# A change to a kernel

A Trainium2 kernel in raw Bass. Each change is traced through the code before it is run; then its result is given, and at the end why.

## The inputs

From the reference program:

~~~python
kernel_name = 'mk_flamingo_gated_d1_seqx_r4_252ca5'
~~~

The reference program's inputs, by name, type and shape:

~~~text
x: float32 [16, 100, 512]
ctx_2048: float32 [16, 361, 512]
g_xattn: float32 [1]
g_ffn: float32 [1]
L0_xattn_Wq: float32 [512, 512]
L0_xattn_Wk: float32 [512, 512]
L0_xattn_Wv: float32 [512, 512]
L0_ffn_router_w: float32 [8, 512]
L0_ffn_w_gate_up: float32 [8, 512, 2048]
L0_ffn_w_down: float32 [8, 1024, 512]
L0_ffn_shared_gate_up: float32 [512, 2048]
L0_ffn_shared_down: float32 [1024, 512]
~~~

## The kernel

This version passes the check below. Parts that the changes do not touch are left out, as marked.

~~~python
from contextlib import ExitStack
import concourse.bass as bass
from concourse import mybir
F32 = mybir.dt.float32
F32R = mybir.dt.float32r
F16 = mybir.dt.float16
I32 = mybir.dt.int32
U32 = mybir.dt.uint32
ALU = mybir.AluOpType
ACT = mybir.ActivationFunctionType
AX = mybir.AxisListType
MULT, ADD, SUB = ALU.mult, ALU.add, ALU.subtract
P = 128
# ... lines 14 to 29 stand in the diff
KF = FQ // P
SLOTS = 2 * P
NT = SLOTS // P
ROUTE_V = 19
ROUTE_STEPS = 15
class Waits:
    def __init__(self, engine):
        self.engine, self.seen = engine, {}
    def wait_ge(self, sem, value):
        if value > self.seen.get(sem.name, 0):
            self.engine.wait_ge(sem, value)
            self.seen[sem.name] = value
class Kernel:
    pass
def carver(arena):
    offset = 0
    def carve(rows, shape, dt):
        nonlocal offset
        count = 1
        for n in shape:
            count *= n
        words = -(-count * mybir.dt.size(dt) // 4)
        view = arena[0:rows, offset:offset + words]
        offset += words
        assert offset <= arena.shape[1]
        if dt != arena.dtype:
            view = view.bitcast(dt)[:, 0:count]
        if len(shape) == 1:
            return view
        names = " ".join("abcd"[:len(shape)])
        return view.rearrange(f"p ({names}) -> p {names}", **dict(zip("abcd", shape)))
    return carve
def lay_out(k, nc, stack):
    def sem(name):
        return stack.enter_context(nc.semaphore(name))
    def sb(name, shape, dt, scope=stack):
        return scope.enter_context(nc.sbuf_tensor(name, shape, dt))
    k.bank = [stack.enter_context(nc.psum_tensor(f"bank{i}", [P, 512], F32)) for i in range(8)]
    N, B, D, KD, H = k.N, k.B, k.D, k.KD, k.H
    k.ident32 = sb("ident32", [P, P], F32)
    k.ident16 = sb("ident16", [P, P], F16)
    k.gates = sb("gates", [P, 2], F32)
    k.x_all = sb("x_all", [N, B, D], F32)
    k.ln_raw = sb("ln_raw", [N, B, 6], F32)
    k.ln_mv = sb("ln_mv", [N, B, 2], F32)
    k.ln_var = sb("ln_var", [N, B], F32)
# ... lines 76 to 82 stand in the diff
        def buf(name, shape, dt):
# ... lines 84 to 90 stand in the diff
        k.k_raw = carve(P, [k.NMT, D], F32)
        k.q_raw = carve(N, [D], F32)
        k.sumsq = [buf(f"sumsq{i}", [P, k.NMT + 1, H], F32) for i in range(2)]
        k.rms = [buf(f"rms{i}", [P, k.NMT + 1, H], F32) for i in range(2)]
        k.rms_tmp = buf("rms_tmp", [P, k.NMT + 1, H], F32)
        k.normed = [buf(f"normed{i}", [P, D], F32) for i in range(2)]
# ... lines 97 to 107 stand in the diff
    carve_r, carve = carver(arena_r), carver(arena)
    def late(name, shape, dt):
        return sb(name, shape, dt)
    k.w_raw = [carve(P, [PART], F32) for _ in range(2)]
# ... lines 112 to 114 left out
    k.rows = [carve(P, [D], F32) for _ in range(4)]
# ... lines 116 to 131 left out
    k.before = carve(N, [N], F16)
# ... lines 133 to 137 left out
    k.list_ids = carve(P, [E, NT], I32)
    k.w_raw += [late(f"w_raw{i}", [P, PART], F32) for i in range(2, 4)]
    k.xnT += [[late(f"xnT_{p}{c}", [P, KD, CW], F32R) for p in ("hi", "lo")] for c in range(2, NCH)]
    k.w_split += [[[late(f"w{n}{s}_{p}", [P, PART], F32R) for p in ("hi", "lo")]
# ... lines 142 to 165 stand in the diff
        sem(n) for n in ("scored", "exped", "weighted", "outs_cleared", "outs_taken", "out_turned",
                         "finish_v", "x1_made"))
    k.moe_constants, k.router_zero, k.router_turned, k.router_high, k.router_low = (
        sem(n) for n in ("moe_constants", "router_zero", "router_turned", "router_high", "router_low"))
    k.rt_normal, k.rt_turned, k.rt_high, k.rt_low, k.rt_small = (
        sem(n) for n in ("rt_normal", "rt_turned", "rt_high", "rt_low", "rt_small"))
    k.logits_made, k.logits_copied, k.logits_turned, k.gate_tanh, k.ranked, k.xs_made = (
        sem(n) for n in ("logits_made", "logits_copied", "logits_turned", "gate_tanh", "ranked", "xs_made"))
    k.counts_made, k.sweeps_v = (sem(n) for n in ("counts_made", "sweeps_v"))
    k.shared_down, k.x2_made, k.y_cleared = (sem(n) for n in ("shared_down", "x2_made", "y_cleared"))
    k.first = sweep_semaphores(sem, "first", it0=16, u0=4)
    k.again = sweep_semaphores(sem, "again", it0=0, u0=0)
class Sweep:
    pass
def sweep_semaphores(sem, name, it0, u0):
    r = Sweep()
    r.name, r.it0, r.u0 = name, it0, u0
    r.w_in = [sem(f"{name}_w_in{i}") for i in range(4)]
    r.w_high, r.w_low = sem(f"{name}_w_high"), sem(f"{name}_w_low")
    r.gu, r.silu, r.mult = sem(f"{name}_gu"), sem(f"{name}_silu"), sem(f"{name}_mult")
    r.h_high, r.h_low, r.routed_down = (sem(f"{name}_{n}") for n in ("h_high", "h_low", "routed_down"))
    r.ids_in = sem(f"{name}_ids_in")
    r.rows_in = [sem(f"{name}_rows_in{i}") for i in range(4)]
    r.xt_turned, r.xt_high, r.xt_low = (sem(f"{name}_{n}") for n in ("xt_turned", "xt_high", "xt_low"))
    r.residual_in = [sem(f"{name}_residual_in{i}") for i in range(NT)]
    r.y_added = sem(f"{name}_y_added")
    r.y_out = [sem(f"{name}_y_out{i}") for i in range(NT)]
    return r
def windows(k, s):
    return [(it, s - 24 * it) for it in (s // 24 - 1, s // 24, s // 24 + 1) if -2 <= it < k.B]
def unit_at(k, s):
    return (s // 24, s % 24 // 3, s % 3) if 0 <= s < 24 * k.B else None
def turn_order(k):
# ... lines 199 to 205 stand in the diff
    return order, {name: n for n, name in enumerate(order)}
def bank_of_turn(k, name):
    return (k.turn_place[name] + 1) % 2
def projection_end(i):
    return (12 * i + 11) * 24 // 84
def taken_slot(i):
    return max(projection_end(i) + 1, PACK_SLOTS[0] + 1) if i == 1 else projection_end(i) + 1
# ... lines 213 to 232 stand in the diff
            if 0 <= it + 1 < k.B:
                for t in range(4):
                    for half in range(2):
# ... lines 236 to 243 left out
                        pe_weighted_values(k, PE, w, it, g)
        if s == 354:
            pe_turn_router(k, PE, w)
# ... lines 247 to 284 stand in the diff
    t = i // 2
    rows, j, (a, c) = k.rows_of(t), m // 3, PAIR[m % 3]
# ... lines 287 to 296 stand in the diff
                w.wait_ge(k.v_copied, 3 * b_ + i_ // 2 + 1)
            else:
                w.wait_ge(k.squared, 4 * b_ + i_ // 2 + 1)
# ... lines 300 to 302 left out
def pe_turn_pack(k, PE, w, b, t, half):
    rows, pack = (P, k.k_pack[t]) if t < k.NMT else (k.N, k.q_pack)
# ... lines 305 to 308 left out
    wait_turn_bank(k, w, ("pack", b, t, half))
    pairs = k.H // 4
    psum = turned_pack(k, b, t, half)
    for a in range(pairs):
        pair = pairs * half + a
        turned = PE.transpose(psum[:, a, 0:rows], pack[0:rows, 2 * pair:2 * pair + 2, :].rearrange("p a c -> p (a c)"),
                              k.ident16[0:rows, 0:rows])
    turned.then_inc(k.pack_turned, 1)
def turned_pack(k, b, t, half):
    bank = k.bank[bank_of_turn(k, ("pack", b, t, half))]
# ... lines 319 to 328 left out
def pe_weighted_values(k, PE, w, b, g):
    n = 8 * b + g
    w.wait_ge(k.outs_cleared, 2)
# ... lines 332 to 341 left out
def pe_turn_outputs(k, PE, w, b, z):
    w.wait_ge(k.outs_taken, 8 * b + 4 * z + 4)
    wait_turn_bank(k, w, ("out", b, z))
    bank = k.bank[bank_of_turn(k, ("out", b, z))]
    for j in range(4):
        turned = PE.transpose(bank[0:k.N, P * j:P * j + P], k.outT[z][:, j, :], k.ident32[:])
    turned.then_inc(k.out_turned, 1)
def act_attention(k):
# ... lines 350 to 363 stand in the diff
        for it, i in windows(k, s):
            if it + 2 < k.B:
                for t in range(4):
# ... lines 367 to 388 left out
            act_route(k, A, w, 0, s - 355)
        if 355 + ROUTE_STEPS <= s < 355 + ROUTE_STEPS + 2:
# ... lines 391 to 420 stand in the diff
    i = 2 * t + 1 if t < k.NMT else 6
    rows = k.rows_of(t)
    dst = k.k_raw[0:rows, t, :] if t < k.NMT else k.q_raw
    psum = projection_bank(k, b, i)[0:rows, :]
    n = 4 * b + t
    w.wait_ge(k.projected, 7 * b + i + 1)
    w.wait_ge(k.scaled, n - 3)
    A.activation(dst, psum, ACT.Copy).then_inc(k.raw_copied, 1)
    w.wait_ge(k.summed, n)
    A.activation(k.square[0:rows, :], psum, ACT.Square).then_inc(k.squared, 1)
def act_copy_values(k, A, w, b, t):
    m = k.rows_of(t)
    psum = projection_bank(k, b, 2 * t)[0:m, :].rearrange("p (h d) -> p h d", d=HD)
    w.wait_ge(k.projected, 7 * b + 2 * t + 1)
    w.wait_ge(k.weighted, 8 * (b - 2))
    A.activation(k.values[b % 3][0:m, t, :, 0:HD], psum, ACT.Copy).then_inc(k.v_copied, 1)
# ... lines 437 to 442 left out
def act_pack_high(k, A, w, b, t):
    rows, _, pack, (first, second), _ = pack_views(k, t)
    wide = pack[0:rows, :, first:second + HD].rearrange("p h (s d) -> p h s d", d=HD)[:, :, ::(second - first) // HD, :]
    w.wait_ge(k.scaled, 4 * b + t + 1)
    w.wait_ge(k.pack_turned, 8 * (b - 1) + 2 * t + 2)
    A.activation(wide, normed_view(k, t).unsqueeze(2).to_broadcast([rows, k.H, 2, HD]), ACT.Copy).then_inc(k.pack_high, 1)
def act_copy_pack(k, A, w, b, t, half):
    psum = turned_pack(k, b, t, half)
# ... lines 451 to 456 stand in the diff
        for z in range(2):
            rows = slice(k.HROW * z, k.HROW * z + k.HROW)
# ... lines 459 to 461 left out
def act_exp(k, A, w, s):
# ... lines 463 to 466 left out
    A.activation(k.probs[n % 2][:, t],
                 k.bank[4 + s % 2][:, 0:GH * k.N].rearrange("p (h n) -> p h n", h=GH),
                 ACT.Exp, scale=float(HD) ** -0.5).then_inc(k.exped, 1)
def act_take_outputs(k, A, w, b, g):
# ... lines 471 to 473 left out
    A.activation(k.outT[z][:, g % 4, :], k.bank[6 + g % 2][:, 0:k.N], ACT.Copy).then_inc(k.outs_taken, 1)
def dve_attention(k):
# ... lines 476 to 493 stand in the diff
                    if i == SRC_SLOTS[t] + 2:
                        dve_source_low(k, V, w, it + 2, t)
                if i == SRC_SLOTS[3] - 2:
                    dve_normalise_x(k, V, w, it + 2)
                for n in range(7):
                    if i == taken_slot(n) + 1:
# ... lines 500 to 510 stand in the diff
                        dve_scale(k, V, w, it + 1, t)
                    if it + 1 == 0 and i == PACK_SLOTS[t] + 2:
# ... lines 513 to 526 left out
            dve_part_low(k, k.first, V, w, s - 355 - ROUTE_STEPS)
    return w
# ... lines 529 to 591 stand in the diff
    else:
        w.wait_ge(k.pack_low_v, n - 1)
    V.tensor_tensor(normed_view(k, t), src[0:rows].rearrange("p (h d) -> p h d", d=HD),
                    k.rms[b % 2][0:rows, t, :].unsqueeze(2).to_broadcast([rows, k.H, HD]), MULT).then_inc(k.scaled, 1)
def pack_low(k, engine, t):
    rows, _, pack, (first, _), low = pack_views(k, t)
    return engine.tensor_tensor(pack[0:rows, :, low:low + HD], normed_view(k, t), pack[0:rows, :, first:first + HD], SUB)
def dve_finish(k, V, w, b, z, step):
# ... lines 600 to 612 stand in the diff
        w.wait_ge(k.gates_ready, 1)
        w.wait_ge(k.finish_v, 2 * n + 2)
        V.scalar_tensor_tensor(out=xb, in0=o, scalar=k.gates[0:k.N, 0:1], in1=xb, op0=MULT, op1=ADD).then_inc(k.x1_made, 1)
def pool_attention(k):
    G, w = k.G, Waits(k.G)
    G.memset(k.ident32[:], 0.0).then_inc(k.ident32_made, 1)
# ... lines 619 to 661 stand in the diff
    if place < 2:
        w.wait_ge(k.squared, 4 * k.B)
# ... lines 664 to 675 left out
def pe_turn_router(k, PE, w):
    bank = route_bank(k, 0)
    w.wait_ge(k.router_in, 16)
    wait_route_bank(k, w, 0)
    for j in range(k.KD):
        turned = PE.transpose(bank[:, P * j:P * j + k.E], k.rows[0][0:k.E, P * j:P * j + P], k.ident32[0:k.E, 0:k.E])
    turned.then_inc(k.router_turned, 1)
    w.wait_ge(k.moe_constants, k.n_moe_constants)
def act_router_high(k, A, w):
    w.wait_ge(k.router_turned, 1)
    w.wait_ge(k.router_zero, 2)
    A.activation(k.wrT[0][:, :, 0:k.E], turned_rows(k, route_bank(k, 0), k.E), ACT.Copy).then_inc(k.router_high, 1)
def dve_router_zero(k, V, w):
    w.wait_ge(k.projected, 7 * k.B)
# ... lines 690 to 696 left out
def pe_route(k, PE, w, c, step):
    place = 1 + 7 * c
    j = step - 1
    if 0 <= j < CT:
        w.wait_ge(k.rt_normal, CT * c + j + 1)
        wait_route_bank(k, w, place + j)
        bank = route_bank(k, place + j)
        for i in range(k.KD):
            turned = PE.transpose(bank[:, P * i:P * i + k.N], k.rows[j][0:k.N, P * i:P * i + P],
# ... lines 706 to 708 left out
        bank = route_bank(k, place + CT)
# ... lines 710 to 717 left out
    if step == CT + 4:
        bank = route_bank(k, place + CT + 1)
        w.wait_ge(k.logits_copied, c + 1)
        wait_route_bank(k, w, place + CT + 1)
        for i in range(CT):
            turned = PE.transpose(bank[0:k.N, k.E * i:k.E * i + k.E], k.logitsT[:, k.N * i:k.N * i + k.N],
                                  k.ident32[0:k.E, 0:k.E])
        turned.then_inc(k.logits_turned, 1)
    if step == CT + 7:
        bank = route_bank(k, place + CT + 2)
# ... lines 728 to 736 left out
def act_route(k, A, w, c, step):
    place = 1 + 7 * c
    j = step - 2
    if 0 <= j < CT:
        w.wait_ge(k.rt_turned, CT * c + j + 1)
        A.activation(k.xnT[c][0][:, :, k.N * j:k.N * j + k.N], turned_rows(k, route_bank(k, place + j), k.N),
                     ACT.Copy).then_inc(k.rt_high, 1)
    if step == CT + 3:
        w.wait_ge(k.logits_made, c + 1)
        w.wait_ge(k.logits_turned, c)
        A.activation(k.logitsT[:], route_bank(k, place + CT)[0:k.E, 0:k.CW], ACT.Copy).then_inc(k.logits_copied, 1)
# ... lines 748 to 750 left out
def dve_route(k, V, w, c, step):
    b0 = CT * c
    before = ROUTE_V * c
# ... lines 754 to 760 stand in the diff
        V.tensor_scalar(k.rows[step][0:k.N, :], k.x_all[:, b, :], k.ln_mv[:, b, 0:1], k.ln_rstd[:, b:b + 1],
                        SUB, MULT).then_inc(k.rt_normal, 1)
    j = step - 3
    if 0 <= j < CT:
        high, low = (t[:, :, k.N * j:k.N * j + k.N] for t in k.xnT[c])
        w.wait_ge(k.rt_high, CT * c + j + 1)
        V.tensor_tensor(low, turned_rows(k, route_bank(k, place + j), k.N), high.bitcast(F32),
                        SUB).then_inc(k.rt_low, 1)
    if step == CT + 5:
# ... lines 770 to 772 left out
        w.wait_ge(k.rt_small, before + 1)
        for i in range(CT):
            V.max(k.top[:, i, :], k.logits[:, i, :]).then_inc(k.rt_small, 1)
    if step == CT + 6:
        w.wait_ge(k.rt_small, before + 5)
# ... lines 778 to 780 left out
        V.tensor_scalar(k.gate[:], k.gate[:], 0.5, 0.5, MULT, ADD).then_inc(k.rt_small, 1)
        w.wait_ge(k.rt_small, before + 9)
        V.tensor_copy(k.expert[:], k.top_index[:, :, 0]).then_inc(k.rt_small, 1)
        w.wait_ge(k.rt_small, before + 10)
        V.tensor_tensor(k.gate_rstd[:], k.gate[:], k.ln_rstd[:, b0:b0 + CT], MULT).then_inc(k.rt_small, 1)
        w.wait_ge(k.rt_small, before + 11)
# ... lines 787 to 825 left out
def pool_moe_constants(k, G, w):
    w.wait_ge(k.projected, 7 * k.B)
    w.wait_ge(k.summed, 4 * k.B)
    w.wait_ge(k.scaled, 4 * k.B)
    G.iota(k.token_id[:], [[k.N, k.B]], base=0, channel_multiplier=1).then_inc(k.moe_constants, 1)
# ... lines 831 to 836 left out
    G.iota(k.none_fill[:], [[0, k.E * k.CAP // P]], base=k.T, channel_multiplier=0).then_inc(k.moe_constants, 1)
# ... lines 838 to 840 left out
        G.memset(t[:], 0.0).then_inc(k.moe_constants, 1)
    w.wait_ge(k.moe_constants, 7)
# ... lines 843 to 868 stand in the diff
    for part in range(2):
        sp_load_part(k, k.first, SP, w, part)
    w.wait_ge(k.moe_constants, k.n_moe_constants)
    SP.dma_start(k.rows[0][0:k.E, :], k.w_router).then_inc(k.router_in, 16)
    return w
def part_source(k, r, part):
    u, which = divmod(part, 3)
# ... lines 876 to 886 left out
def sp_load_part(k, r, SP, w, part):
    src = part_source(k, r, part)
    w.wait_ge(r.w_low, part - 3)
    SP.dma_start(k.w_raw[part % 4][:].rearrange("p (a c) -> p a c", a=src.shape[1]), src).then_inc(r.w_in[part % 4], 16)
# ... lines 891 to 895 left out
def act_part_high(k, r, A, w, part):
    u, which = divmod(part, 3)
    w.wait_ge(r.w_in[part % 4], 16 * (part // 4 + 1))
# ... lines 899 to 901 left out
def dve_part_low(k, r, V, w, part):
    u, which = divmod(part, 3)
    high, low = k.w_split[u % 3][which]
# ... lines 905 to 909 left out
    bank = k.bank[product_bank(r, it, j, which)]
# ... lines 911 to 966 left out
    for it in range(16):
# ... lines 968 to 991 left out
        for chunk, step in route_at(point + j):
# ... lines 993 to 996 left out
    for it in range(16):
# ... lines 998 to 1008 left out
        for part in shared_splits(it):
# ... lines 1010 to 1018 left out
        for chunk, step in route_at(point + j):
# ... lines 1020 to 1027 left out
    for it in range(16):
# ... lines 1029 to 1039 left out
        for part in shared_splits(it):
# ... lines 1041 to 1049 left out
        for chunk, step in route_at(point + j):
# ... lines 1051 to 1054 left out
        V.scalar_tensor_tensor(out=k.x_all[:, b, :], in0=k.bank[4 + j][0:k.N, :], scalar=k.gates[0:k.N, 1:2],
                               in1=k.x_all[:, b, :], op0=MULT, op1=ADD).then_inc(k.x2_made, 1)
# ... lines 1057 to 1071 left out
        for chunk, step in route_at(point):
# ... lines 1073 to 1076 left out
    for part in range(2, n_parts(k, k.first)):
# ... lines 1078 to 1080 left out
def pe_turn_rows(k, r, PE, w, e, i):
# ... lines 1082 to 1089 left out
    bank = k.bank[turned_bank(e, i)]
    for j in range(k.KD):
        turned = PE.transpose(bank[:, P * j:P * j + P], k.rows[n % 4][:, P * j:P * j + P], k.ident32[:])
# ... lines 1093 to 1102 left out
def dve_rows_low(k, r, V, w, e, i):
    high, low = (t[:, :, P * i:P * i + P] for t in k.xnT[e % 2])
# ... lines 1105 to 1206 left out
def dve_add_residual(k, r, V, w, e):
    for i in range(NT):
        w.wait_ge(r.routed_down, NT * (4 * e + 3) + i + 1)
        w.wait_ge(r.residual_in[i], 16 * (e + 1))
        V.scalar_tensor_tensor(out=k.y_rows[i][:], in0=k.bank[4 + NT * (e % 2) + i][:], scalar=k.gates[:, 1:2],
                               in1=k.y_rows[i][:], op0=MULT, op1=ADD).then_inc(r.y_added, 1)
def pool_routed(k, r, G, w):
# ... lines 1214 to 1216 left out
        if e:
            pool_scatter(k, r, G, w, e - 1)
        pool_gather_residual(k, r, G, w, e)
# ... lines 1220 to 1234 stand in the diff
    k.rows_of = lambda t: min(P, k.M - P * t) if t < k.NMT else k.N
    k.first_slot, k.last_slot = -55, 24 * k.B + 18
    k.turn_names, k.turn_place = turn_order(k)
    k.n_constants, k.n_moe_constants = 3 + 2 + 4 + 2, 12
    k.E, k.F = w_down.shape[0], w_down.shape[1]
    k.T, k.NCH, k.CW, k.NQ = k.B * k.N, k.B // CT, CT * k.N, k.F // FQ
# ... lines 1241 to 1246 left out
    stack = ExitStack()
# ... lines 1248 to 1279 left out
    for part in range(n_parts(k, r)):
# ... lines 1281 to 1288 left out
    for part in range(3):
# ... lines 1290 to 1294 left out
    for part in range(3):
# ... lines 1296 to 1312 left out
def kernel(**inputs):
    import numpy as np
    import concourse.bacc as bacc
# ... lines 1316 to 1323 stand in the diff
    build_program(nc, *args, out)
    result = run_bass_kernel_spmd(nc, [arrays], core_ids=[0])
    return result.results[0]["out"]
~~~

## The check

Each version is built for the chip and then run in the instruction-level simulator with its race detector on. The run must end, and the outputs must be finite and agree with the reference within bounds. A version can fail by a data race, a semaphore race, a deadlock, NaN or inf, wrong values, a read of memory that it has not written, or a refusal by the build. The simulator fills memory that was never written with NaN and refuses most reads of bytes that still belong to an earlier tile. The race detector takes semaphore waits and drains, with what follows from them, as order. Queue order serves between TensorE's matmuls and transposes, except in the row-tile case below; on another engine it does not order a compute instruction's write after an earlier compute instruction's read, whatever the distance. It also counts as data races, when nothing orders them, two engines on one PSUM bank and 32-partition quadrant, reads included; two matmuls from different row tiles of one tiling mode into one bank and quadrant; and two Pool instructions in which different Q7 cores both read or both write the same 16 partitions, the cores being counted from each operand's start partition. A wait on an engine's compute instruction covers its earlier compute instructions. Most reads of SBUF or PSUM bytes last written under another tensor's name are refused, padding included.

## Change 1, to the kernel above

~~~diff
--- before.py
+++ after.py
@@ -14,16 +14,19 @@
 LN_EPS = 1e-5
 RMS_EPS = 1e-6
 RSQRT_MAGIC = 0x5F3759DF
-RSQRT_STEPS = 13
+RSQRT_STEPS = 10
+LN_EVENTS = 2 * 4 + 1 + RSQRT_STEPS
+RMS_EVENTS = 1 + RSQRT_STEPS
 HD = 16
 GH = 4
 SRC_SLOTS = (-3, 0, 9, 17)
+WEIGHT_SLOTS = (-55, -49, -46)
 RMS_SLOT = 25
 PACK_SLOTS = (8, 10, 12, 15)
 PACK_T_SLOTS = ((11, 12), (13, 14), (15, 16), (18, 20))
 PV_SLOT = 4
 OUT_SLOTS = (15, 27)
-X1_SLOT = 13
+X1_SLOT = 8
 PAIR = ((0, 0), (0, 1), (1, 0))
 CT = 4
 FQ = 256
@@ -76,7 +79,7 @@
     k.ln_rstd = sb("ln_rstd", [N, B], F32)
     k.ln_tmp = sb("ln_tmp", [N, B], F32)
     arena_r = sb("arena_f32r", [P, 2 * 3 * KD * D + 2 * 2 * KD * P + 32], F32R)
-    arena = sb("arena_f32", [P, (5 + 1 + 1 + k.NMT + 1) * D], F32)
+    arena = sb("arena_f32", [P, 2 * KD * k.M + (1 + 1 + k.NMT + 1) * D], F32)
     carve_r, carve = carver(arena_r), carver(arena)
     scope = ExitStack()
     with scope:
@@ -84,7 +87,7 @@
             return sb(name, shape, dt, scope)
         k.wqT = [carve_r(P, [KD, D], F32R) for _ in range(2)]
         k.wkvT = [carve_r(P, [KD, 2, D], F32R) for _ in range(2)]
-        k.raw = [carve(P, [D], F32) for _ in range(5)]
+        k.ctx_raw = [carve(P, [KD, k.M], F32) for _ in range(2)]
         k.srcT = [[carve_r(P, [KD, P], F32R) for _ in range(2)] for _ in range(2)]
         k.xn = carve(N, [D], F32)
         k.square = carve(P, [D], F32)
@@ -97,11 +100,13 @@
         k.k_pack = [buf(f"k_pack{t}", [P, H, k.HROW], F16) for t in range(k.NMT)]
         k.q_pack = buf("q_pack", [N, H, k.HROW], F16)
         k.kT = [buf(f"kT{i}", [P, H // 2, k.NMT * P], F16) for i in range(2)]
+        k.w_stage = [t[:].rearrange("p a c -> p (a c)").bitcast(F32)[:, 0:KD * D]
+                     .rearrange("p (k d) -> p k d", k=KD) for t in k.kT]
         k.qT = [buf(f"qT{i}", [P, H // 2, 2 * N], F16) for i in range(2)]
         k.values = [buf(f"values{i}", [P, k.NMT, H, HD + 1], F32) for i in range(3)]
         k.probs = [buf(f"probs{i}", [P, k.NMT, GH, N], F32) for i in range(2)]
         k.outT = [buf(f"outT{i}", [P, 4, N], F32) for i in range(2)]
-        k.heads_out = buf("heads_out", [N, H, HD], F32)
+        k.heads_out = buf("heads_out", [N, H // 2, HD], F32)
         k.inv_sum = buf("inv_sum", [N, H], F32)
     E, CW, NCH, MS = k.E, k.CW, k.NCH, k.MAX_SWEEPS
     PART = KD * FQ
@@ -142,24 +147,25 @@
                    for n in ("gate", "up", "down")] for s in range(1, 3)]
     k.hT = [[late("hT_hi0", [P, KF, CW], F32R), late("hT_lo0", [P, KF, CW], F32R)],
             [late("hT_hi1", [P, KF, CW], F32R), carve_r(P, [KF, CW], F32R)]]
-    k.hidden = [carve(P, [CW], F32), late("hidden1", [P, CW], F32)]
+    k.hidden = [carve(P, [CW], F32) for _ in range(2)]
     k.y_rows = [late(f"y_rows{i}", [P, D], F32) for i in range(NT)]
     lay_out_semaphores(k, sem)
 def lay_out_semaphores(k, sem):
     k.x_in = [sem(f"x_in{i}") for i in range(4)]
-    k.raw_in = [sem(f"raw_in{i}") for i in range(5)]
+    k.ctx_in = [sem(f"ctx_in{i}") for i in range(2)]
+    k.weights_in = [sem(f"weights_in{i}") for i in range(4)]
     k.gates_in, k.router_in, k.lists_cleared, k.table_out, k.x2_out = (
         sem(n) for n in ("gates_in", "router_in", "lists_cleared", "table_out", "x2_out"))
     k.rows_out = [sem(f"rows_out{i}") for i in range(4)]
     k.gates_ready, k.ident32_made, k.ident16_made, k.constants_made = (
         sem(n) for n in ("gates_ready", "ident32_made", "ident16_made", "constants_made"))
-    k.w_turned, k.w_high, k.w_low = (sem(n) for n in ("w_turned", "w_high", "w_low"))
-    k.ln_v, k.ln_p, k.xn_made = (sem(n) for n in ("ln_v", "ln_p", "xn_made"))
+    k.w_high, k.w_low = (sem(n) for n in ("w_high", "w_low"))
+    k.ln_v, k.xn_made = (sem(n) for n in ("ln_v", "xn_made"))
     k.src_turned, k.src_high, k.src_low, k.projected = (
         sem(n) for n in ("src_turned", "src_high", "src_low", "projected"))
     k.v_copied, k.raw_copied, k.squared, k.summed = (
         sem(n) for n in ("v_copied", "raw_copied", "squared", "summed"))
-    k.rms_v, k.rms_p, k.scaled = (sem(n) for n in ("rms_v", "rms_p", "scaled"))
+    k.rms_v, k.scaled = (sem(n) for n in ("rms_v", "scaled"))
     k.pack_high, k.pack_low_v, k.pack_low_p, k.pack_turned, k.kt_copied = (
         sem(n) for n in ("pack_high", "pack_low_v", "pack_low_p", "pack_turned", "kt_copied"))
     k.scored, k.exped, k.weighted, k.outs_cleared, k.outs_taken, k.out_turned, k.finish_v, k.x1_made = (
@@ -199,7 +205,7 @@
     order = []
     for s in range(k.first_slot, k.last_slot):
         for it, i in windows(k, s):
-            order += [("src", it + 2, t) for t in range(4) if it + 2 < k.B and i == SRC_SLOTS[t]]
+            order += [("src", it + 2)] if it + 2 < k.B and i == SRC_SLOTS[3] else []
             order += [("pack", it + 1, t, half) for t in range(4) for half in range(2)
                       if 0 <= it + 1 < k.B and i == PACK_T_SLOTS[t][half]]
             order += [("out", it, z) for z in range(2) if it >= 0 and i == OUT_SLOTS[z]]
@@ -213,20 +219,14 @@
 def pe_attention(k):
     PE, w = k.PE, Waits(k.PE)
     w.wait_ge(k.ident32_made, 2)
-    for n in range(8):
-        pe_turn_weight(k, PE, w, n)
-    w.wait_ge(k.w_low, 8)
     w.wait_ge(k.ident16_made, 1)
     for s in range(k.first_slot, k.last_slot):
         if unit_at(k, s + 1):
             pe_scores(k, PE, w, s + 1)
-        if -55 <= s < -51:
-            pe_turn_weight(k, PE, w, 8 + s + 55)
         for it, i in windows(k, s):
             if it + 2 < k.B:
-                for t in range(4):
-                    if i == SRC_SLOTS[t]:
-                        pe_turn_source(k, PE, w, it + 2, t)
+                if i == SRC_SLOTS[3]:
+                    pe_turn_source(k, PE, w, it + 2)
                 for n in range(84):
                     if n * 24 // 84 == i:
                         pe_project(k, PE, w, it + 2, n)
@@ -247,38 +247,22 @@
         if 355 <= s < 355 + ROUTE_STEPS:
             pe_route(k, PE, w, 0, s - 355)
     return w
-def weight_bank(n):
-    return (0, 2, 3, 4, 5, 6)[n % 6] if n < 8 else 4 + n - 8
-def pe_turn_weight(k, PE, w, n):
-    w.wait_ge(k.raw_in[n % 5], 16 * (n // 5 + 1))
-    w.wait_ge(k.w_low, n - 5)
-    for j in range(k.KD):
-        turned = PE.transpose(k.bank[weight_bank(n)][:, P * j:P * j + P], k.raw[n % 5][:, P * j:P * j + P],
-                              k.ident32[:])
-    turned.then_inc(k.w_turned, 1)
 def wait_turn_bank(k, w, name):
     place = k.turn_place[name]
     if place >= 2:
         kind, *at = k.turn_names[place - 2]
         if kind == "src":
-            w.wait_ge(k.src_low, 4 * at[0] + at[1] + 1)
+            w.wait_ge(k.src_low, 4 * at[0] + 4)
         elif kind == "out":
             w.wait_ge(k.finish_v, 4 * at[0] + 2 * at[1] + 2)
         else:
             w.wait_ge(k.kt_copied, 8 * at[0] + 2 * at[1] + at[2] + 1)
-def pe_turn_source(k, PE, w, b, t):
-    rows = k.rows_of(t)
-    if t < k.NMT:
-        n = 12 + k.NMT * b + t
-        src = k.raw[n % 5][0:rows, :]
-        w.wait_ge(k.raw_in[n % 5], 16 * (n // 5 + 1))
-    else:
-        src = k.xn
-        w.wait_ge(k.xn_made, b + 1)
-    wait_turn_bank(k, w, ("src", b, t))
-    bank = k.bank[bank_of_turn(k, ("src", b, t))]
+def pe_turn_source(k, PE, w, b):
+    w.wait_ge(k.xn_made, b + 1)
+    wait_turn_bank(k, w, ("src", b))
+    bank = k.bank[bank_of_turn(k, ("src", b))]
     for j in range(k.KD):
-        turned = PE.transpose(bank[:, P * j:P * j + rows], src[:, P * j:P * j + P], k.ident32[0:rows, 0:rows])
+        turned = PE.transpose(bank[:, P * j:P * j + k.N], k.xn[:, P * j:P * j + P], k.ident32[0:k.N, 0:k.N])
     turned.then_inc(k.src_turned, 1)
 def pe_project(k, PE, w, b, n):
     i, m = divmod(n, 12)
@@ -287,10 +271,9 @@
     place = 7 * b + i
     bank = k.bank[2 + (place + 1) % 2]
     weight = k.wqT[c][:, j] if i == 6 else k.wkvT[c][:, j, 1 - i % 2, :]
+    w.wait_ge(k.w_low, 2 * (2 if i == 6 else i % 2) + j // 2 + 1)
     if m == 0:
         w.wait_ge(k.src_low, 4 * b + t + 1)
-        if i == 6:
-            w.wait_ge(k.w_low, 12)
         if place >= 2:
             b_, i_ = divmod(place - 2, 7)
             if i_ in (0, 2, 4):
@@ -350,14 +333,14 @@
     A, w = k.A, Waits(k.A)
     for i, g in enumerate((k.g_xattn, k.g_ffn)):
         A.dma_start(k.gates[:, i:i + 1], g.rearrange("(a n) -> a n", a=1).to_broadcast([P, 1])).then_inc(k.gates_in, 16)
-    for n in range(8):
-        act_weight_high(k, A, w, n)
-    w.wait_ge(k.constants_made, k.n_constants)
     for s in range(k.first_slot, k.last_slot):
+        if s in WEIGHT_SLOTS:
+            for n in range(2):
+                act_weight_high(k, A, w, 2 * WEIGHT_SLOTS.index(s) + n)
+        if s == -24:
+            w.wait_ge(k.constants_made, k.n_constants)
         if unit_at(k, s):
             act_exp(k, A, w, s)
-        if -54 <= s < -50:
-            act_weight_high(k, A, w, 8 + s + 54)
         if s == -24:
             w.wait_ge(k.gates_in, 32)
             A.activation(k.gates[:], k.gates[:], ACT.Tanh).then_inc(k.gates_ready, 1)
@@ -391,30 +374,31 @@
             act_part_high(k, k.first, A, w, s - 355 - ROUTE_STEPS)
     return w
 def weight_views(k, n):
-    bank = k.bank[weight_bank(n)]
-    kind, j = divmod(n, 4)
-    if kind == 2:
-        src = bank[:].rearrange("p (k c) -> p k c", k=k.KD)
-        return src, *(t[:, :, P * j:P * j + P] for t in k.wqT)
-    src = bank[:].rearrange("p (k c s) -> p k s c", k=k.KD, s=2)
-    c0 = k.D // 2 * kind + P // 2 * j
-    return src, *(t[:, :, :, c0:c0 + P // 2] for t in k.wkvT)
+    kind, half = divmod(n, 2)
+    j = slice(2 * half, 2 * half + 2)
+    split = [t[:, j, :] for t in k.wqT] if kind == 2 else [t[:, j, 1 - kind, :] for t in k.wkvT]
+    return k.w_stage[kind % 2][:, j, :], *split
 def act_weight_high(k, A, w, n):
     src, high, _ = weight_views(k, n)
-    w.wait_ge(k.w_turned, n + 1)
+    w.wait_ge(k.weights_in[n % 4], 16 * (n // 4 + 1))
     A.activation(high, src, ACT.Copy).then_inc(k.w_high, 1)
 def source_views(k, b, t):
     rows = k.rows_of(t)
-    bank = k.bank[bank_of_turn(k, ("src", b, t))]
-    psum = bank[:].rearrange("p (k r) -> p k r", k=k.KD)[:, :, 0:rows]
-    return psum, *(s[:, :, 0:rows] for s in k.srcT[t % 2])
+    if t < k.NMT:
+        src = k.ctx_raw[b % 2][:, :, P * t:P * t + rows]
+    else:
+        src = k.bank[bank_of_turn(k, ("src", b))][:].rearrange("p (k r) -> p k r", k=k.KD)[:, :, 0:rows]
+    return src, *(s[:, :, 0:rows] for s in k.srcT[t % 2])
 def act_source_high(k, A, w, b, t):
-    psum, high, _ = source_views(k, b, t)
+    src, high, _ = source_views(k, b, t)
     n = 4 * b + t
-    w.wait_ge(k.src_turned, n + 1)
+    if t < k.NMT:
+        w.wait_ge(k.ctx_in[b % 2], 16 * (b // 2 + 1))
+    else:
+        w.wait_ge(k.src_turned, b + 1)
     if n >= 2:
         w.wait_ge(k.projected, 7 * ((n - 2) // 4) + min(2 * ((n - 2) % 4) + 1, 6) + 1)
-    A.activation(high, psum, ACT.Copy).then_inc(k.src_high, 1)
+    A.activation(high, src, ACT.Copy).then_inc(k.src_high, 1)
 def projection_bank(k, b, i):
     return k.bank[2 + (7 * b + i + 1) % 2]
 def act_take_heads(k, A, w, b, t):
@@ -451,6 +435,7 @@
     pairs = slice(k.H // 4 * half, k.H // 4 * (half + 1))
     w.wait_ge(k.pack_turned, 8 * b + 2 * t + half + 1)
     w.wait_ge(k.scored, 24 * (b - 1))
+    w.wait_ge(k.w_low, 6)
     if t < k.NMT:
         copied = A.activation(k.kT[b % 2][:, pairs, P * t:P * t + P].bitcast(F32), psum.bitcast(F32), ACT.Copy)
     else:
@@ -476,18 +461,18 @@
     V, w = k.V, Waits(k.V)
     w.wait_ge(k.ident32_made, 2)
     V.tensor_copy(k.ident16[:], k.ident32[:]).then_inc(k.ident16_made, 1)
-    for n in range(8):
-        dve_weight_low(k, V, w, n)
-    w.wait_ge(k.constants_made, k.n_constants)
+    for bank in k.bank[6:8]:
+        V.memset(bank[:, 0:k.N], 0.0).then_inc(k.outs_cleared, 1)
     for s in range(k.first_slot, k.last_slot):
-        if -53 <= s < -49:
-            dve_weight_low(k, V, w, 8 + s + 53)
-        if s == -49:
-            w.wait_ge(k.w_low, 12)
-            for bank in k.bank[6:8]:
-                V.memset(bank[:, 0:k.N], 0.0).then_inc(k.outs_cleared, 1)
+        if s in WEIGHT_SLOTS:
+            for n in range(2):
+                dve_weight_low(k, V, w, 2 * WEIGHT_SLOTS.index(s) + n)
+        if s == -47:
+            w.wait_ge(k.constants_made, 2)
+        if s == -24:
+            w.wait_ge(k.constants_made, k.n_constants)
         for c in range(4):
-            dve_layer_norm(k, V, w, c, 0, s + 42 - 5 * c)
+            dve_layer_norm(k, V, w, c, 0, s + (41 - 14 * c))
         for it, i in windows(k, s):
             if it + 2 < k.B:
                 for t in range(4):
@@ -500,11 +485,7 @@
                         if n not in (0, 2, 4):
                             dve_sum_squares(k, V, w, it + 2, n // 2)
                 if i == RMS_SLOT:
-                    dve_rms_begin(k, V, w, it + 2)
-                if it + 2 == 0 and i == RMS_SLOT + 1:
-                    for step in range(1, RSQRT_STEPS):
-                        w.wait_ge(k.rms_v, step + 1)
-                        rsqrt_step(V, k.rms[0][:], k.rms_tmp[:], k.sumsq[0][:], step).then_inc(k.rms_v, 1)
+                    dve_rms(k, V, w, it + 2)
             if 0 <= it + 1 < k.B:
                 for t in range(4):
                     if i == PACK_SLOTS[t]:
@@ -529,63 +510,64 @@
 def rsqrt_step(engine, y, t, x, i):
     if i == 0:
         return engine.tensor_scalar(y.bitcast(I32), x.bitcast(I32), -0.5, float(RSQRT_MAGIC), MULT, ADD)
-    if i % 4 == 1:
-        return engine.tensor_tensor(t, y, y, MULT)
-    if i % 4 == 2:
+    if i % 3 == 1:
+        return engine.scalar_tensor_tensor(out=t, in0=y, scalar=-0.5, in1=y, op0=MULT, op1=MULT)
+    if i % 3 == 2:
         return engine.tensor_tensor(t, t, x, MULT)
-    if i % 4 == 3:
-        return engine.tensor_scalar(t, t, -0.5, 1.5, MULT, ADD)
-    return engine.tensor_tensor(y, y, t, MULT)
+    return engine.scalar_tensor_tensor(out=y, in0=t, scalar=1.5, in1=y, op0=ADD, op1=MULT)
 def dve_weight_low(k, V, w, n):
     src, high, low = weight_views(k, n)
     w.wait_ge(k.w_high, n + 1)
     V.tensor_tensor(low, src, high.bitcast(F32), SUB).then_inc(k.w_low, 1)
 def dve_layer_norm(k, V, w, c, x1, step):
-    n = 4 * x1 + c
+    before = LN_EVENTS * (4 * x1 + c)
     if 0 <= step < CT:
         if x1:
             w.wait_ge(k.x1_made, 2 * (CT * c + CT))
         else:
             w.wait_ge(k.x_in[c], 16)
         V.bn_stats(k.ln_raw[:, CT * c + step, :], k.x_all[:, CT * c + step, :]).then_inc(k.ln_v, 1)
+    part = slice(CT * c, CT * c + CT)
     if step == CT:
-        part = slice(CT * c, CT * c + CT)
-        w.wait_ge(k.ln_v, 10 * n + 4)
+        w.wait_ge(k.ln_v, before + 4)
         for b in range(CT * c, CT * c + CT):
             V.bn_aggr(k.ln_mv[:, b, :], k.ln_raw[:, b, :]).then_inc(k.ln_v, 1)
-        w.wait_ge(k.ln_v, 10 * n + 8)
+        w.wait_ge(k.ln_v, before + 8)
         V.tensor_scalar(k.ln_var[:, part], k.ln_mv[:, part, 1], LN_EPS, None, ADD).then_inc(k.ln_v, 1)
-        w.wait_ge(k.ln_v, 10 * n + 9)
+        w.wait_ge(k.ln_v, before + 9)
         rsqrt_step(V, k.ln_rstd[:, part], k.ln_tmp[:, part], k.ln_var[:, part], 0).then_inc(k.ln_v, 1)
+    if step == CT + 1:
+        for i in range(1, RSQRT_STEPS):
+            w.wait_ge(k.ln_v, before + 9 + i)
+            rsqrt_step(V, k.ln_rstd[:, part], k.ln_tmp[:, part], k.ln_var[:, part], i).then_inc(k.ln_v, 1)
 def dve_source_low(k, V, w, b, t):
-    psum, high, low = source_views(k, b, t)
+    src, high, low = source_views(k, b, t)
     w.wait_ge(k.src_high, 4 * b + t + 1)
-    V.tensor_tensor(low, psum, high.bitcast(F32), SUB).then_inc(k.src_low, 1)
+    V.tensor_tensor(low, src, high.bitcast(F32), SUB).then_inc(k.src_low, 1)
 def dve_normalise_x(k, V, w, b):
-    w.wait_ge(k.ln_p, 12 * (b // CT + 1))
-    w.wait_ge(k.src_turned, 4 * b)
+    w.wait_ge(k.ln_v, LN_EVENTS * (b // CT + 1))
+    w.wait_ge(k.src_turned, b)
     V.tensor_scalar(k.xn, k.x_all[:, b, :], k.ln_mv[:, b, 0:1], k.ln_rstd[:, b:b + 1], SUB, MULT).then_inc(k.xn_made, 1)
-def rms_done(k, b):
-    return (k.rms_v, 1 + RSQRT_STEPS) if b == 0 else (k.rms_p, 12 * b)
 def dve_sum_squares(k, V, w, b, t):
     rows = k.rows_of(t)
     w.wait_ge(k.squared, 4 * b + t + 1)
     if b >= 2:
-        w.wait_ge(*rms_done(k, b - 2))
+        w.wait_ge(k.rms_v, RMS_EVENTS * (b - 1))
     V.tensor_reduce(k.sumsq[b % 2][0:rows, t, :], k.square[0:rows, :].rearrange("p (h d) -> p h d", d=HD),
                     AX.X, ADD).then_inc(k.summed, 1)
-def dve_rms_begin(k, V, w, b):
+def dve_rms(k, V, w, b):
     s = k.sumsq[b % 2][:]
-    before = 0 if b == 0 else 1 + RSQRT_STEPS + 2 * (b - 1)
+    before = RMS_EVENTS * b
     w.wait_ge(k.summed, 4 * b + 4)
     V.tensor_scalar(s, s, 1.0 / HD, RMS_EPS, MULT, ADD).then_inc(k.rms_v, 1)
     w.wait_ge(k.scaled, 4 * (b - 2) + 4)
-    w.wait_ge(k.rms_v, before + 1)
-    rsqrt_step(V, k.rms[b % 2][:], k.rms_tmp[:], s, 0).then_inc(k.rms_v, 1)
+    for step in range(RSQRT_STEPS):
+        w.wait_ge(k.rms_v, before + step + 1)
+        rsqrt_step(V, k.rms[b % 2][:], k.rms_tmp[:], s, step).then_inc(k.rms_v, 1)
 def dve_scale(k, V, w, b, t):
     rows, src, _, _, _ = pack_views(k, t)
     n = 4 * b + t
-    w.wait_ge(*rms_done(k, b))
+    w.wait_ge(k.rms_v, RMS_EVENTS * (b + 1))
     w.wait_ge(k.raw_copied, n + 1)
     if n >= 6:
         w.wait_ge(k.pack_low_p, n - 5)
@@ -600,13 +582,13 @@
     n = 2 * b + z
     heads = slice(16 * z, 16 * z + 16)
     turned = k.bank[bank_of_turn(k, ("out", b, z))][0:k.N, :].rearrange("n (h c) -> n h c", c=32)
-    o = k.heads_out[:, heads, :]
+    o = k.heads_out[:]
     xb = k.x_all[:, b, :].rearrange("p (h d) -> p h d", d=HD)[:, heads, :]
     if step == 0:
         w.wait_ge(k.out_turned, n + 1)
         V.reciprocal(k.inv_sum[:, heads], turned[:, :, HD]).then_inc(k.finish_v, 1)
         w.wait_ge(k.finish_v, 2 * n + 1)
-        w.wait_ge(k.x1_made, n - 1)
+        w.wait_ge(k.x1_made, n)
         V.tensor_tensor(o, turned[:, :, 0:HD], k.inv_sum[:, heads].unsqueeze(2).to_broadcast([k.N, 16, HD]),
                         MULT).then_inc(k.finish_v, 1)
     if step == 1:
@@ -619,43 +601,24 @@
     w.wait_ge(k.ident32_made, 1)
     G.affine_select(out=k.ident32[:], in_=k.ident32[:], compare_op=ALU.not_equal, fill=1.0, base=0,
                     pattern=[[-1, P]], channel_multiplier=1).then_inc(k.ident32_made, 1)
+    for t in k.sumsq:
+        G.memset(t[:], 1.0).then_inc(k.constants_made, 1)
     for t in k.values:
         G.memset(t[:, :, :, HD:HD + 1], 1.0).then_inc(k.constants_made, 1)
-    for t in k.sumsq:
-        G.memset(t[:], 1.0).then_inc(k.constants_made, 1)
     for t in k.k_pack + [k.q_pack] + k.qT:
         G.memset(t[:].bitcast(F32), 0.0).then_inc(k.constants_made, 1)
     for s in range(k.first_slot, k.last_slot):
-        for c in range(4):
-            if s == -42 + 5 * c + CT:
-                pool_layer_norm(k, G, w, c, 0)
         for it, i in windows(k, s):
-            if 0 < it + 2 < k.B and i == RMS_SLOT + 1:
-                pool_rms(k, G, w, it + 2)
             if 0 < it + 1 < k.B:
                 for t in range(4):
                     if i == PACK_SLOTS[t] + 2:
                         w.wait_ge(k.pack_high, 4 * (it + 1) + t + 1)
                         pack_low(k, G, t).then_inc(k.pack_low_p, 1)
-        for c in range(4):
-            if s == 96 * (c + 1) + X1_SLOT + CT:
-                pool_layer_norm(k, G, w, c, 1)
         if s == 352:
             pool_moe_constants(k, G, w)
         if 355 <= s < 355 + ROUTE_STEPS:
             pool_route(k, G, w, 0, s - 355)
     return w
-def pool_layer_norm(k, G, w, c, x1):
-    n, part = 4 * x1 + c, slice(CT * c, CT * c + CT)
-    w.wait_ge(k.ln_v, 10 * n + 10)
-    for step in range(1, RSQRT_STEPS):
-        w.wait_ge(k.ln_p, 12 * n + step - 1)
-        rsqrt_step(G, k.ln_rstd[:, part], k.ln_tmp[:, part], k.ln_var[:, part], step).then_inc(k.ln_p, 1)
-def pool_rms(k, G, w, b):
-    w.wait_ge(k.rms_v, 1 + RSQRT_STEPS + 2 * b)
-    for step in range(1, RSQRT_STEPS):
-        w.wait_ge(k.rms_p, 12 * (b - 1) + step - 1)
-        rsqrt_step(G, k.rms[b % 2][:], k.rms_tmp[:], k.sumsq[b % 2][:], step).then_inc(k.rms_p, 1)
 def route_bank(k, place):
     return k.bank[2 + place % 2]
 def wait_route_bank(k, w, place):
@@ -754,7 +717,7 @@
     place = 1 + 7 * c
     if step < CT:
         b = b0 + step
-        w.wait_ge(k.ln_p, 12 * (4 + c + 1))
+        w.wait_ge(k.ln_v, LN_EVENTS * (4 + c + 1))
         if c == 0 and step == 0:
             w.wait_ge(k.router_turned, 1)
         w.wait_ge(k.rows_out[step], 16 * c)
@@ -843,26 +806,29 @@
     G.affine_select(out=k.before[:], in_=k.ones16[:], compare_op=ALU.is_gt, fill=0.0, base=0,
                     pattern=[[1, k.N]], channel_multiplier=-1).then_inc(k.moe_constants, 1)
     G.dma_start(k.lists.rearrange("(p c) o -> p (c o)", p=P), k.none_fill[:]).then_inc(k.lists_cleared, 16)
+def sp_load_weights(k, SP, w, kind):
+    w.wait_ge(k.w_low, 2 * (kind - 1))
+    for half in range(2):
+        j = slice(2 * half, 2 * half + 2)
+        SP.dma_start(k.w_stage[kind % 2][:, j, :], (k.w_v, k.w_k, k.w_q)[kind][:, j, :]).then_inc(k.weights_in[2 * (kind % 2) + half], 16)
+def sp_load_context(k, SP, w, b):
+    if b >= 2:
+        w.wait_ge(k.src_low, 4 * (b - 2) + k.NMT)
+    SP.dma_start(k.ctx_raw[b % 2], k.ctxT[b]).then_inc(k.ctx_in[b % 2], 16)
+def sp_load_x(k, SP, c):
+    SP.dma_start(k.x_all[:, CT * c:CT * c + CT, :],
+                 k.x[CT * c:CT * c + CT].rearrange("b n d -> n b d")).then_inc(k.x_in[c], 16)
 def sp_attention(k):
     SP, w = k.SP, Waits(k.SP)
-    weights = [(t, j) for t in (k.w_k, k.w_v, k.w_q) for j in range(k.KD)]
-    tiles = [(b, t) for b in range(k.B) for t in range(k.NMT)]
-    for n in range(12 + len(tiles)):
-        if n >= 17:
-            b, t = tiles[n - 17]
-            w.wait_ge(k.src_turned, 4 * b + t + 1)
-        else:
-            w.wait_ge(k.w_turned, n - 4)
-        if n < 12:
-            t, j = weights[n]
-            SP.dma_start(k.raw[n % 5][:], t[P * j:P * j + P, :]).then_inc(k.raw_in[n % 5], 16)
-        else:
-            b, t = tiles[n - 12]
-            rows = k.rows_of(t)
-            SP.dma_start(k.raw[n % 5][0:rows, :], k.ctx[b, P * t:P * t + rows, :]).then_inc(k.raw_in[n % 5], 16)
-        for c in {18: (0, 1), 19: (2, 3)}.get(n, ()):
-            SP.dma_start(k.x_all[:, CT * c:CT * c + CT, :],
-                         k.x[CT * c:CT * c + CT].rearrange("b n d -> n b d")).then_inc(k.x_in[c], 16)
+    sp_load_weights(k, SP, w, 0)
+    sp_load_context(k, SP, w, 0)
+    sp_load_weights(k, SP, w, 1)
+    sp_load_x(k, SP, 0)
+    sp_load_weights(k, SP, w, 2)
+    for b in range(1, k.B):
+        sp_load_context(k, SP, w, b)
+        for c in range(1, 4) if b == 1 else ():
+            sp_load_x(k, SP, c)
     w.wait_ge(k.projected, 7 * k.B)
     w.wait_ge(k.summed, 4 * k.B)
     w.wait_ge(k.scaled, 4 * k.B)
@@ -1220,15 +1186,15 @@
     pool_scatter(k, r, G, w, k.E - 1)
     for i in range(NT):
         w.wait_ge(r.y_out[i], 16 * k.E)
-def build_program(nc, x, ctx, g_xattn, g_ffn, w_q, w_k, w_v, w_router, w_gate_up, w_down,
+def build_program(nc, x, ctxT, g_xattn, g_ffn, w_q, w_k, w_v, w_router, w_gate_up, w_down,
                   w_sh_gate_up, w_sh_down, out):
     k = Kernel()
     k.PE, k.A, k.V, k.G, k.SP = nc.tensor, nc.scalar, nc.vector, nc.gpsimd, nc.sync
-    k.x, k.ctx, k.g_xattn, k.g_ffn, k.w_q, k.w_k, k.w_v = x, ctx, g_xattn, g_ffn, w_q, w_k, w_v
+    k.x, k.ctxT, k.g_xattn, k.g_ffn, k.w_q, k.w_k, k.w_v = x, ctxT, g_xattn, g_ffn, w_q, w_k, w_v
     k.w_router, k.w_gate_up, k.w_down = w_router, w_gate_up, w_down
     k.w_sh_gate_up, k.w_sh_down = w_sh_gate_up, w_sh_down
     k.B, k.N, k.D = x.shape
-    k.M = ctx.shape[1]
+    k.M = ctxT.shape[3]
     k.KD, k.H = k.D // P, k.D // HD
     k.HROW = P // 2
     k.NMT = -(-k.M // P)
@@ -1316,8 +1282,14 @@
     from concourse.bass_utils import run_bass_kernel_spmd
     nc = bacc.Bacc("TRN2", target_bir_lowering=False, num_devices=1)
     arrays, args = {}, []
+    def by_partition(t):
+        return t.reshape(-1, P, t.shape[-1]).transpose(1, 0, 2)
+    kv = np.concatenate([inputs["L0_xattn_Wk"], inputs["L0_xattn_Wv"]])
+    laid_out = {"ctx_2048": np.stack([by_partition(np.asarray(c).T) for c in inputs["ctx_2048"]]),
+                "L0_xattn_Wq": by_partition(np.asarray(inputs["L0_xattn_Wq"]).T),
+                "L0_xattn_Wk": by_partition(kv[0::2].T), "L0_xattn_Wv": by_partition(kv[1::2].T)}
     for name in _INS:
-        arrays[name] = np.ascontiguousarray(inputs[name])
+        arrays[name] = np.ascontiguousarray(laid_out.get(name, inputs[name]))
         args.append(nc.dram_tensor(name, arrays[name].shape, mybir.dt.from_np(arrays[name].dtype),
                                    kind="ExternalInput").ap())
     out = nc.dram_tensor("out", arrays["x"].shape, F32, kind="ExternalOutput").ap()
~~~

### Trace

1. Hunks in order.
- Constants: `RSQRT_STEPS` 13 to 10, new `LN_EVENTS` = 19 and `RMS_EVENTS` = 11, `WEIGHT_SLOTS`, `X1_SLOT` 13 to 8.
- `arena` size; `k.raw` replaced by two `k.ctx_raw`; `k.w_stage` as F32 views of `k.kT`; `heads_out` halved; second `hidden` moved into the arena.
- Semaphores: `ctx_in`, `weights_in` added; `raw_in`, `w_turned`, `ln_p`, `rms_p` dropped.
- Turn order: one `("src", b)` per batch instead of four.
- PE: no weight or context transposes; `pe_project` waits on `w_low` per weight half.
- ACT and DVE: weights at three slots, constants waits moved to s = -47 and s = -24, early clear of banks 6 and 7.
- Newton steps in three operations, all on DVE; Pool's layer-norm and RMS removed.
- `dve_finish`: `x1_made` wait n - 1 to n. Pool: `sumsq` memsets first.
- SP: new load order. Host: transposed context and weights.

2. Newton. Steps 1 to 9 are three iterations: `t = (y*-0.5)*y`, `t = t*x`, `y = (t+1.5)*y`, which is y(1.5 - 0.5xy²). The old steps 1 to 12 were also three iterations. All operands are SBUF, start at one partition, and the in-place output has its input's addresses. Values hold.

3. Event counts. A layer norm increments `ln_v` 4 + 4 + 1 + 1 + 9 = 19 times. `before + 9 + i` for i = 1 is before + 10, the step-0 event; for i = 9 it is before + 18. RMS has 1 + 10 = 11; step 0 waits `before + 1`, step 9 `before + 10`. Every read-after-write and write-after-read within these DVE chains therefore has a wait. `dve_sum_squares` for b waits 11(b - 1), the end of batch b - 2, owner of the same `sumsq`.

4. Are the layer norms issued in the counted order? With `s + (41 - 14 * c)`, c = 0 runs s = -41..-36, c = 1 -27..-22, c = 2 -13..-8, c = 3 1..6. `dve_normalise_x` for b = 0 is at s = -33 and wants 19; for b = 4 at s = 63 and wants 38. Both are already issued. The X1 call on DVE is among omitted lines; with its evident start at 96(c+1) + 8, c = 0 runs from s = 104 and c = 3 from 392 to 397, below `last_slot` 402. The output turns for the last batch of a chunk are at 24·3 + 27 = 99, five slots earlier; the exact finish slots are left out. The X1 write of `ln_mv` follows `normalise_x`'s read because the wait on `before + 4` covers all earlier DVE instructions.

5. Weight layout. Old `"p (k c s) -> p k s c"` put row 2c + s of the concatenated Wk, Wv at `wkvT[:, k, s, c]`. The host's `kv[0::2].T` and `kv[1::2].T` give s = 0 and s = 1. Kind 0 is `w_v`, written to index `1 - kind` = 1; `pe_project` for even i reads `1 - i % 2` = 1. Kind 1 goes to 0, read by odd i. `by_partition` gives [p, k, d] = Wᵀ[128k + p, d], as the transposes did. Context becomes [B, 128, 4, M], so `ctxT.shape[3]` is M. Matches.

6. Staging. `kT` has 16·384 f16 = 3072 fp32 words per partition (NMT is 3: seven projections, four sources), and 2048 are used. Kind 2 reuses `kT[0]` after `w_low >= 2`, which follows both ACT and DVE reads of kind 0. `weights_in[n % 4]` targets are 16 for n = 0..3 and 32 for n = 4, 5; the second DMA on a semaphore comes after its first wait. `act_copy_pack` waits `w_low >= 6` before writing `kT`. Bytes stay under `kT`'s name. Could the weight wait be short for the matmul? i even j = 3 wants 2, i odd j = 3 wants 4, i = 6 j = 3 wants 6: exact.

7. Startup deadlock? SP issues weights 0, context 0, weights 1, x 0 without waiting, then weights 2 on `w_low >= 2`. ACT does n = 0, 1 at s = -55, context high for t = 0 near -50, n = 2, 3 at -49, n = 4, 5 at -46; DVE matches. PE's first K projection is slot 12·24//84 = 3, s = -45, after DVE's s = -49. No cycle.

8. Context buffers. Load b waits `src_low >= 4(b-2) + 3`, so t = 0, 1, 2 of batch b - 2 were read by ACT (through `src_high`) and DVE. `ctx_in[b % 2]` reaches 16(b//2 + 1); the last, b = 15, is 128. The increment is ordered after the earlier wait by the same chain.

9. Turn banks. Source b is at i = 17; per period come out z = 1 at 3, packs at 11 to 15, out z = 0 at 15, pack at 16, src at 17, packs at 18 and 20. Eleven turns per period is odd, but banks come from `turn_place`, so parity follows. The pack at 20 sits two places after src and waits `src_low >= 4b + 4`, DVE slot 19, fed by ACT slot 18 and PE slot 17. Src itself waits out z = 0 through `finish_v`. `xn` is rewritten only after `src_turned >= b`, and PE waits `xn_made >= b + 1`. No loop of waits appears.

10. Constants. ACT now copies `values[0]` (slot about -44) while Pool may still write the ones. `A.activation(k.values[b % 3][0:m, t, :, 0:HD]...` and `G.memset(t[:, :, :, HD:HD + 1]...` name disjoint bytes. Would interleaved strides be flagged? The passing `act_route` already writes slice j + 1 of `xnT` while DVE may read slice j, with no wait between. PE reads the ones only after `exped`, issued behind ACT's s = -24 wait. `sumsq` memsets are Pool's first two, covered by `constants_made >= 2` at s = -47; first reduction is later. The `k_pack` and `qT` writers start after -24 on both ACT and DVE. Closed.

11. Banks 6 and 7 are cleared at the start; no weight transposes touch them now, and `pe_weighted_values` waits `outs_cleared >= 2`. Banks 2 and 3 receive no weights, so the first projections need no release.

12. `heads_out` is one 16-head buffer. The write for n waits `x1_made >= n`, the completion of n - 1's reader; output turns are 12 slots apart, so that reader is issued earlier. Closed.

13. Arena. Size is 8M + 3072 words, the old 5632; they are equal at M = 320. Late views now hold one more `CW` of words there. The omitted carves do not allow the sum, so no finding can rest on it. Late reuse is behind `projected`, `summed` and `scaled` at 16 batches, which cover `ctx_raw`, `xn`, `square`, `k_raw` and `q_raw`, and also DVE's RMS reads.

14. Removed Pool work: `pack_low` on Pool still waits `pack_high`, which ACT issues after `scaled`, so `normed` is ordered. `dve_scale` waits `11(b+1)`, issued at i = 25 of b - 2, seven slots before the first scale. `dve_route` waits 19·5 = 95 for c = 0, which ends with the first X1 norm.

15. Weighing: no fault was found in the printed lines. The riskiest new access is the weight staging inside `kT`, closed by `w.wait_ge(k.w_low, 6)` in `act_copy_pack` and `2 * (kind - 1)` on SP. The remaining doubt is the arena total and the unseen finish slots. The forecast is a pass.

Verdict before the run: it passes the check (chance of passing: 84 in 100).

### Result

The version passed the check. It also gave the right result on a Trainium2 chip.

## Why change 1 passed

A near version failed with a semaphore race:

~~~text
SemaphoreRace: Activation (I-1321) waits for semaphore $106 weights_in0 >= 16, which can be met by SP (I-49) (incremented it to 16) and also by SP (I-52) (incremented it to 32): on hardware the wait may pass after either.
~~~

From that version to this one (the hunks that bear on the fault; 14 others are left out):

~~~diff
--- before.py
+++ after.py
@@ -152,5 +154,5 @@
     k.x_in = [sem(f"x_in{i}") for i in range(4)]
     k.ctx_in = [sem(f"ctx_in{i}") for i in range(2)]
-    k.weights_in = [sem(f"weights_in{i}") for i in range(2)]
+    k.weights_in = [sem(f"weights_in{i}") for i in range(4)]
     k.gates_in, k.router_in, k.lists_cleared, k.table_out, k.x2_out = (
         sem(n) for n in ("gates_in", "router_in", "lists_cleared", "table_out", "x2_out"))
@@ -379,5 +381,5 @@
 def act_weight_high(k, A, w, n):
     src, high, _ = weight_views(k, n)
-    w.wait_ge(k.weights_in[n % 2], 16 * (n // 2 + 1))
+    w.wait_ge(k.weights_in[n % 4], 16 * (n // 4 + 1))
     A.activation(high, src, ACT.Copy).then_inc(k.w_high, 1)
 def source_views(k, b, t):
@@ -829,5 +811,5 @@
     for half in range(2):
         j = slice(2 * half, 2 * half + 2)
-        SP.dma_start(k.w_stage[kind % 2][:, j, :], (k.w_v, k.w_k, k.w_q)[kind][:, j, :]).then_inc(k.weights_in[half], 16)
+        SP.dma_start(k.w_stage[kind % 2][:, j, :], (k.w_v, k.w_k, k.w_q)[kind][:, j, :]).then_inc(k.weights_in[2 * (kind % 2) + half], 16)
 def sp_load_context(k, SP, w, b):
     if b >= 2:
~~~

The easiest place to break was weight staging. `sp_load_weights` for kinds 0 and 1 wait on `w_low` for -2 and 0, so SP issues both without waiting, and both can be in flight together.

The near version incremented `k.weights_in[half]`, so the half-0 DMAs of kinds 0 and 1 shared `weights_in0`. The message names SP I-49 (to 16) and I-52 (to 32) as both able to meet the ACT wait for 16. The counts 16 and 32 make them the first and second DMAs on that semaphore, which in the order of the printed `sp_attention` are the half-0 loads of kinds 0 and 1.

The rule is in the message, and the Trainium skill's DMA page agrees: with two DMAs in flight on one semaphore, increments of the later can fill the count before the earlier has landed. It asks for one semaphore per in-flight slot.

The passing version uses `k.weights_in[2 * (kind % 2) + half]` over four semaphores. Kinds 0 and 1 no longer share one. Kind 2 returns to semaphores 0 and 1, but only after `w.wait_ge(k.w_low, 2 * (kind - 1))`, which is 2. That needs DVE's n = 0 and 1, which wait on `w_high`, which follows ACT's waits for 16. ACT's `16 * (n // 4 + 1)` then asks 32 for n = 4 and 5. The same wait protects the bytes of `kT[0]` from being overwritten early.

The trace in hindsight. Step 6 decided it: "the second DMA on a semaphore comes after its first wait", which is the ordering the near version lacked. It did not say that kinds 0 and 1 fly together, though step 7 notes that SP issues both without waiting.

One phrase in step 10 is false: "`sumsq` memsets are Pool's first two". They follow the `ident32` memset and `affine_select`; they are the first two increments of `constants_made`, so the wait for 2 still covers them.

Step 4 assumed the X1 layer-norm call on DVE, and step 13 left the arena total open because several carves are omitted; step 10's account of `exped` also rests partly on left-out lines. The pass settles the arena fit and shows no race at those places in the simulator; the chip result was right too.

To carry over. When DMA loads are regrouped onto fewer or shared semaphores and a wait names less than their total, check for each semaphore that its next DMA is issued only after a chain from the wait on the previous one, or from the previous one's completion; loads issued without such a chain need separate semaphores, or a wait for their total, as the two loads on `gates_in` have here (32).
